# A change to a kernel

A Trainium2 kernel in raw Bass. Each change is traced through the code before it is run; then its result is given, and at the end why.

## The inputs

The reference program's inputs, by name, type and shape:

~~~text
x: float32 [2, 1024, 256]
ctx_1024: float32 [2, 77, 256]
g_xattn: float32 [1]
g_ffn: float32 [1]
L0_xattn_Wq: float32 [256, 256]
L0_xattn_bq: float32 [256]
L0_xattn_Wk: float32 [256, 256]
L0_xattn_bk: float32 [256]
L0_xattn_Wv: float32 [256, 256]
L0_xattn_bv: float32 [256]
L0_ffn_gamma: float32 [256]
L0_ffn_beta: float32 [256]
L0_ffn_router_w: float32 [8, 256]
L0_ffn_W1: float32 [8, 256, 1024]
L0_ffn_W2: float32 [8, 1024, 256]
~~~

## The kernel

This version passes the check below. Parts that the changes do not touch are left out, as marked.

~~~python
from contextlib import ExitStack
import concourse.bass as bass
from concourse import mybir
ALU = mybir.AluOpType
ACT = mybir.ActivationFunctionType
AX = mybir.AxisListType
F32, F16, BF16, I32 = mybir.dt.float32, mybir.dt.float16, mybir.dt.bfloat16, mybir.dt.int32
P = 128
B, S, D = 2, 1024, 256
C = 77
KD = D // P
NT = B * S // P
G = 4
NG = NT // G
E, H = 8, 1024
HC = H // P
TOP = 2
PAIRS = TOP * NT
TILES = (TOP * B * S + E * (P - 1)) // P
# ... lines 20 to 33 stand in the diff
        def sb(name, shape, dt=F32):
            return stack.enter_context(nc.sbuf_tensor(name, shape, dt))
        def sem(name):
            return stack.enter_context(nc.semaphore(name))
        u_rows = nc.dram_tensor("u_rows", [B * S, D], F32, kind="Internal").ap()
        y_rows = nc.dram_tensor("y_rows", [TRASH + 3 * P, D], F32, kind="Internal").ap()
        ps = stack.enter_context(nc.psum_tensor("ps", [P, 8, 512], F32))
        w_hi = sb("w_hi", [P, NW * CHUNK], F16)
        w_lo = sb("w_lo", [P, NW * CHUNK], F16)
        stage = sb("stage", [P, NSTAGE, CHUNK])
        xs = sb("xs", [P, NT, D])
# ... lines 45 to 51 stand in the diff
        pr = view(5120, 2 * G * C).rearrange("p (n i c) -> p n i c", n=2, i=G)
        pT = view(5760, 512)
        late_hi = w_hi[:, (NW - 2) * CHUNK:].bitcast(F32)
        late_lo = w_lo[:, (NW - 2) * CHUNK:].bitcast(F32)
        wq_sb = late_lo[:, 0:512].rearrange("p (k n) -> p k n", k=KD)
        wk_sb = late_lo[:, 512:1024].rearrange("p (k n) -> p k n", k=KD)
# ... lines 58 to 63 stand in the diff
        at_tile = view(0, PAIRS * TILES // 2, BF16).rearrange("p (k t a) -> p k t a", k=TOP, t=NT)
        coded = view(640, PAIRS * 2 * TILES // 2, BF16).rearrange("p (k t c a) -> p k t c a", k=TOP, t=NT, c=2)
        at_lane = view(1920, PAIRS * P // 2, BF16).rearrange("p (n b) -> p n b", n=PAIRS)
        tot = view(3968, E * NT).rearrange("p (e t) -> p e t", e=E)
        cum = view(4096, E * NT).rearrange("p (e t) -> p e t", e=E)
        pos = view(4224, NT * E).rearrange("p (t e) -> p t e", e=E)
        picked = view(4352, PAIRS * E).rearrange("p (k t e) -> p k t e", k=TOP, t=NT)
        ecmp = view(4608, TILES * E)[0:1].rearrange("p (a e) -> p a e", a=TILES)
        slot = view(4920, 3 * PAIRS).rearrange("p (n c) -> p n c", n=3)
        slot_i = view(5016, 3 * PAIRS, I32).rearrange("p (n c) -> p n c", n=3)
        code = view(5112, 2 * TILES).rearrange("p (n c) -> p n c", n=2)
        dstf = view(5190, 2 * TILES).rearrange("p (n c) -> p n c", n=2)
        etab_f = view(5268, TILES)[0:1]
        ug = view(0, 3 * D).rearrange("p (s d) -> p s d", s=3)
        xf = view(768, D).rearrange("p (k t) -> p k t", k=KD)
        xh = view(1024, 3 * D // 2, F16).rearrange("p (s k t) -> p s k t", s=3, k=KD)
        xl = view(1408, 3 * D // 2, F16).rearrange("p (s k t) -> p s k t", s=3, k=KD)
        hs = view(1792, H)
        hh = view(2816, H // 2, F16)
        hl = view(3328, H // 2, F16)
        ys = view(3840, 3 * D).rearrange("p (s d) -> p s d", s=3)
        ident = sb("ident", [P, P])
        before = sb("before", [P, P], BF16)
        ones_b = sb("ones_b", [P, P], BF16)
        ones_f = sb("ones_f", [P, P])
        lane_no = sb("lane_no", [P, P], BF16)
        tile_no = sb("tile_no", [P, TILES])
        choice_lane = sb("choice_lane", [P, TOP])
# ... lines 92 to 113 stand in the diff
        sel = sb("sel", [P, TOP, NT, E])
        sel_sum = sb("sel_sum", [P, NT * E], BF16)
        edge = sb("edge", [P, E + 1])
        ecnt = sb("ecnt", [P, 4, E])
        ecnt_i = sb("ecnt_i", [P, 2, E], I32)
        dst = sb("dst", [P, TILES], I32)
        src = sb("src", [P, TILES], I32)
        etab = sb("etab", [1, TILES], I32)
# ... lines 122 to 141 stand in the diff
        scattered = [sem(f"scattered{s}") for s in range(3)]
        uT_ready, xf_made, xh_made, x_ready = sem("uT_ready"), sem("xf_made"), sem("xh_made"), sem("x_ready")
        h_ready, silu_done, hT_ready = sem("h_ready"), sem("silu_done"), sem("hT_ready")
        hh_made, split_done = sem("hh_made"), sem("split_done")
# ... lines 146 to 153 stand in the diff
        y_view = y_rows[0:TRASH].rearrange("(k p t) d -> k p t d", k=TOP, p=P)
        def group(ap, g):
            return ap[g // 2, :, G * (g % 2):G * (g % 2) + G, :]
        def weight_source(n):
            e = n // 2
            if n % 2 == 0:
                return w1[e].rearrange("(k p) n -> p k n", p=P)
# ... lines 161 to 173 stand in the diff
            ap = flat[:, 1024 * n:1024 * n + 1024] if n < 6 else view(1024 * (n - 6), 1024)
            return ap.rearrange("p (i d) -> p i d", i=G)
        block = stack.enter_context(nc.Block())
        @block.sync
# ... lines 178 to 196 stand in the diff
                if n >= NSTAGE:
                    sp.wait_ge(w_hi_made, n - NSTAGE + 1)
                    sp.wait_ge(w_lo_made, n - NSTAGE + 1)
                shape = "p (k n) -> p k n"
                sp.dma_start(stage[:, n % NSTAGE].rearrange(shape, k=KD if n % 2 == 0 else HC),
                             weight_source(n)).then_inc(w_in[n % NSTAGE], 16)
            for s in range(3):
                sp.wait_ge(scattered[s], 16 * (TILES // 3))
            for g in range(NG):
                for k in range(TOP):
                    sp.dma_start(y_buf(g, k), y_view[k, :, G * g:G * g + G, :]).then_inc(y_in[g], 16)
            for g in range(NG):
                sp.wait_ge(out_made, g + 1)
                sp.dma_start(group(out_view, g), xs[:, G * g:G * g + G, :]).then_inc(out_written, 16)
            sp.wait_ge(out_written, 16 * NG)
        @block.gpsimd
        def _(pool):
            pool.memset(ident[:], 0.0).then_inc(const_chain, 1)
# ... lines 215 to 235 stand in the diff
            pool.affine_select(out=before[:], in_=before[:], compare_op=ALU.is_gt, fill=0.0, base=0,
                               pattern=[[1, P]], channel_multiplier=-1).then_inc(const_made, 1)
            def numbers(ap, pattern, base, channel):
                pool.iota(ap, pattern=pattern, base=base, channel_multiplier=channel,
                          allow_small_or_imprecise_dtypes=True).then_inc(const_made, 1)
            numbers(lane_no[:], [[1, P]], 0, 0)
            numbers(tile_no[:], [[1, TILES]], 0, 0)
            numbers(choice_lane[:], [[P, TOP]], 1, 1)
# ... lines 244 to 254 stand in the diff
                                        in_offset=bass.IndirectOffsetOnAxis(ap=src[:, col:col + 1], axis=0)
                                        ).then_inc(gathered[j % 3], 16)
            for g in range(NG):
                pool.wait_ge(u_written[g], 16)
# ... lines 259 to 269 left out
        def _(act):
            def upper(n):
                act.wait_ge(w_in[n % NSTAGE], 16 * (n // NSTAGE + 1))
                act.activation(w_hi[:, n * CHUNK:(n + 1) * CHUNK], stage[:, n % NSTAGE], ACT.Copy,
                               scale=W_SCALE).then_inc(w_hi_made, 1)
            def copy(to, of):
                act.activation(to, of, ACT.Copy).then_inc(setup_copied, 1)
            def turned_x(g):
# ... lines 278 to 283 stand in the diff
            act.wait_ge(setup_pe, 2)
            copy(wqT, ps[:, 4].rearrange("p (m d) -> p m d", m=KD))
            act.wait_ge(setup_pe, 3)
            act.wait_ge(setup_copied, 1)
            for m in range(KD):
# ... lines 289 to 324 stand in the diff
                for half in range(2):
                    part = slice(512 * half, 512 * half + 512)
                    act.wait_ge(hT_ready, j * 2 + (half + 1))
                    act.activation(hh[:, part], ps[:, 2 + half], ACT.Copy, scale=H_SCALE).then_inc(hh_made, 1)
            def step(j, s, turn):
                if not isinstance(j, int) or j > 0:
                    upper_hidden(j - 1)
                for half in range(2):
                    act.wait_ge(h_ready, j * 2 + (half + 1))
                    act.activation(hs[:, 512 * half:512 * half + 512], ps[:, half], ACT.Silu,
                                   scale=1.0 / (W_SCALE * X_SCALE)).then_inc(silu_done, 1)
                for n in late(j):
                    upper(n)
            tiles_loop(act, step)
            upper_hidden(TILES - 1)
        @block.vector
        def _(dve):
            steps = [0]
            def link(ins):
                steps[0] += 1
                ins.then_inc(dve_step, 1)
                dve.wait_ge(dve_step, steps[0])
            def lower(n):
                dve.wait_ge(w_hi_made, n + 1)
                dve.scalar_tensor_tensor(out=w_lo[:, n * CHUNK:(n + 1) * CHUNK], in0=stage[:, n % NSTAGE],
                                         scalar=W_SCALE, in1=w_hi[:, n * CHUNK:(n + 1) * CHUNK],
                                         op0=ALU.mult, op1=ALU.subtract).then_inc(w_lo_made, 1)
            def moments(g, which):
                for i in range(G):
                    ins = dve.bn_stats(stats[:, i], xs[:, G * g + i])
                link(ins)
                for i in range(G):
                    ins = dve.bn_aggr(mv[:, which, g % 2, i], stats[:, i])
                link(ins)
# ... lines 359 to 372 stand in the diff
                scores = ps[:, 2, 0:G * C].rearrange("p (i c) -> p i c", i=G)
                link(dve.tensor_reduce(small[:, 0], scores, AX.X, ALU.max))
                dve.tensor_tensor(pr[:, g % 2], scores, small[:, 0].unsqueeze(2).to_broadcast([P, G, C]),
                                  ALU.subtract).then_inc(centred, 1)
            def attend(g):
                dve.wait_ge(exped, g + 1)
                link(dve.tensor_reduce(small[:, 1], pr[:, g % 2], AX.X, ALU.add))
                link(dve.reciprocal(small[:, 2], small[:, 1]))
                if g == 0:
                    dve.wait_ge(gates_made, 1)
                link(dve.tensor_scalar(small[:, 3], small[:, 2], tg[:, 0:1], None, ALU.mult))
                dve.wait_ge(attended, g + 1)
                for i in range(G):
                    row = xs[:, G * g + i]
                    ins = dve.scalar_tensor_tensor(out=row, in0=ps[:, 4 + i // 2, D * (i % 2):D * (i % 2) + D],
                                                   scalar=small[:, 3, i:i + 1], in1=row, op0=ALU.mult, op1=ALU.add)
# ... lines 389 to 418 stand in the diff
                link(ins)
                for i in range(G):
                    ins = dve.max_index(top_no[:, G * g + i], top[:, G * g + i], lg[:, i])
                link(ins)
                for k in range(TOP):
                    ins = dve.tensor_tensor(sel[:, k, own], expert_no[:],
                                            top_no[:, own, k:k + 1].to_broadcast([P, G, E]), ALU.is_equal)
                link(ins)
# ... lines 427 to 451 stand in the diff
            link(dve.tensor_copy(tot, ps[:, 7, NT * E:2 * NT * E].rearrange("p (t e) -> p e t", e=E)))
            flat = "p e t -> p (e t)"
            link(dve.tensor_tensor_scan(cum.rearrange(flat), ones_f[:], tot.rearrange(flat), 0.0, ALU.mult, ALU.add))
            link(dve.tensor_copy(edge[:, 1:E + 1], cum[:, :, NT - 1]))
            link(dve.tensor_tensor(ecnt[:, 0], edge[:, 1:E + 1], edge[:, 0:E], ALU.subtract))
            link(dve.tensor_scalar(ecnt_i[:, 0], ecnt[:, 0], float(P - 1), None, ALU.add))
            link(dve.tensor_scalar(ecnt_i[:, 1], ecnt_i[:, 0], 7, None, ALU.arith_shift_right))
            link(dve.tensor_scalar(ecnt[:, 1], ecnt_i[:, 1], 1.0, None, ALU.max))
            link(dve.tensor_tensor_scan(ecnt[:, 2], ones_f[:, 0:E], ecnt[:, 1], 0.0, ALU.mult, ALU.add))
            link(dve.tensor_tensor(ecnt[:, 3], ecnt[:, 2], ecnt[:, 1], ALU.subtract))
            link(dve.scalar_tensor_tensor(out=ecnt[:, 3], in0=ecnt[:, 3], scalar=float(P), in1=edge[:, 0:E],
                                          op0=ALU.mult, op1=ALU.subtract))
            link(dve.tensor_tensor(cum, cum, tot, ALU.subtract))
            link(dve.tensor_tensor(cum, cum, ecnt[:, 3].unsqueeze(2).to_broadcast([P, E, NT]), ALU.add))
            link(dve.tensor_tensor(pos, ps[:, 7, 0:NT * E].rearrange("p (t e) -> p t e", e=E),
                                   cum.rearrange("p e t -> p t e"), ALU.add))
            for k in range(TOP):
                ins = dve.tensor_tensor(picked[:, k], sel[:, k], pos, ALU.mult)
            link(ins)
            link(dve.tensor_reduce(slot[:, 0], picked.rearrange("p k t e -> p (k t) e"), AX.X, ALU.add))
# ... lines 472 to 488 left out
            dve.tensor_tensor(ecmp, tile_no[0:1].unsqueeze(2).to_broadcast([1, TILES, E]),
                              ecnt[0:1, 2].unsqueeze(1).to_broadcast([1, TILES, E]), ALU.is_ge).then_inc(dve_step, 1)
# ... lines 491 to 501 left out
            dve.tensor_scalar(src[:], dst[:], B * S - 1, None, ALU.bitwise_and).then_inc(index_made, 1)
            link(dve.tensor_copy(smx[:, 0], top[:, :, 0]))
            dve.tensor_tensor(top[:], top[:], smx[:, 0].unsqueeze(2).to_broadcast([P, NT, E]), ALU.subtract).then_inc(w_centred, 1)
# ... lines 505 to 511 left out
            def prepare(j, s):
# ... lines 513 to 520 left out
                dve.tensor_tensor(xl[:, s], xf, xh[:, s], ALU.subtract).then_inc(x_ready, 1)
            def evacuate(j, s, turn):
                dve.wait_ge(y_ready, j + 1)
                if not isinstance(turn, int) or turn > 0:
                    dve.wait_ge(scattered[s], turn * 16)
                dve.tensor_copy(ys[:, s], ps[:, 7, 0:D]).then_inc(y_out, 1)
            def lower_hidden(j):
                for half in range(2):
                    part = slice(512 * half, 512 * half + 512)
                    dve.wait_ge(hh_made, j * 2 + (half + 1))
                    dve.scalar_tensor_tensor(out=hl[:, part], in0=ps[:, 2 + half], scalar=H_SCALE, in1=hh[:, part],
                                             op0=ALU.mult, op1=ALU.subtract).then_inc(split_done, 1)
            def step(j, s, turn):
                if not isinstance(j, int) or j > 1:
                    evacuate(j - 2, (s + 1) % 3, turn - (s < 2))
                if not isinstance(j, int) or j > 0:
                    lower_hidden(j - 1)
                prepare(j + 1, (s + 1) % 3)
                for n in late(j):
                    lower(n)
            prepare(0, 0)
            tiles_loop(dve, step)
# ... lines 543 to 548 stand in the diff
                    for i in range(G):
                        row = xs[:, G * g + i]
                        ins = dve.scalar_tensor_tensor(out=row, in0=y_buf(g, k)[:, i], scalar=wts[:, k, G * g + i:G * g + i + 1],
                                                       in1=row, op0=ALU.mult, op1=ALU.add)
                    if k == 0:
                        ins.then_inc(half_done, 1)
                        dve.wait_ge(half_done, g + 1)
# ... lines 556 to 563 stand in the diff
                for b in range(B):
# ... lines 565 to 574 stand in the diff
                    ins = pe.matmul(ps[:, 5, m * B * C:(m + 1) * B * C], wk_sb[:, k, m * P:(m + 1) * P], ctxT[:, k],
                                    start=(k == 0), stop=(k == KD - 1))
# ... lines 577 to 604 stand in the diff
                for i in range(G):
# ... lines 606 to 657 stand in the diff
            for n in range(PAIRS):
                if n % 8 == 0:
                    pe.wait_ge(coded_made, n // 8 + 1)
                ins = pe.matmul(ps[:, 7, 256:256 + 2 * TILES], at_lane[:, n],
                                coded[:, n // NT, n % NT].rearrange("p c a -> p (c a)"),
                                start=(n == 0), stop=(n == PAIRS - 1))
            ins.then_inc(coded_out, 1)
            def turn_rows(j, s, turn):
                pe.wait_ge(gathered[s], (turn + 1) * 16)
                if not isinstance(j, int) or j > 0:
                    pe.wait_ge(x_ready, j)
                for k in range(KD):
                    ins = pe.transpose(ps[:, 6, k * P:(k + 1) * P], ug[:, s, k * P:(k + 1) * P], ident[:])
                ins.then_inc(uT_ready, 1)
            def hidden(j, s, at):
                pe.wait_ge(x_ready, j + 1)
                if j_of(j) is not None:
                    pe.wait_ge(w_lo_made, 2 * min(j_of(j), E - 1) + 2)
# ... lines 676 to 709 left out
            def step(j, s, turn):
                turn_rows(j + 1, (s + 1) % 3, turn + (s == 2))
                if j_of(j) != 0:
                    turn_hidden(j - 1)
                if j_of(j) is None and s == 0:
                    pe.wait_ge(w_lo_made, NW)
                    known["last"] = place(j - 1)
                at = place(j)
                hidden(j, s, at)
                if j_of(j) != 0:
                    back(j - 1, known["last"])
                known["last"] = at
# ... lines 722 to 743 left out
~~~

## The check

Each version is built for the chip and then run in the instruction-level simulator with its race detector on. The run must end, and the outputs must be finite and agree with the reference within bounds. A version can fail by a data race, a semaphore race, a deadlock, NaN or inf, wrong values, a read of memory that it has not written, or a refusal by the build. The simulator fills memory that was never written with NaN and refuses most reads of bytes that still belong to an earlier tile.

## Change 1, to the kernel above

~~~diff
--- before.py
+++ after.py
@@ -20,14 +20,15 @@
 EPS = 1e-5
 TEMP = 1.5
 BETA = 1.0 / D ** 0.5
-ACT_FILL = [[0, 1], [2, 3], [4, 5], [6], [7, 8], [9]]
-DVE_FILL = [([], [0]), ([1], [2]), ([3], []), ([4], [5]), ([6], []), ([7], [8]), ([9], [])]
+ACT_FILL = [[0, 1], [2], [3, 4], [5, 6], [7, 8]]
+DVE_FILL = [[0], [1], [2, 3], [4, 5], [6, 7, 8]]
 W_SCALE, X_SCALE, H_SCALE = 64.0, 16.0, 16.0
 CHUNK = KD * H
 NW = 2 * E
 NSTAGE = 3
-EARLY = 10
-PEELED = 3
+LATE = [[9, 10], [11], [12], [13], [14], [15]]
+PEELED = len(LATE)
+WARM = 60
 TRASH = TOP * B * S
 def gated_attention_moe(nc, x, ctx, g_x, g_f, wq, bq, wk, bk, wv, bv, gamma, beta, router, w1, w2, out):
     with ExitStack() as stack:
@@ -45,7 +46,6 @@
         arena = sb("arena", [P, 7168])
         def view(start, cols, dt=F32):
             return arena[:, start:start + cols].bitcast(dt) if dt != F32 else arena[:, start:start + cols]
-        xn = view(0, G * D).rearrange("p (i d) -> p i d", i=G)
         xT = view(1024, KD * 512).rearrange("p (k t) -> p k t", k=KD)
         uT = view(2048, KD * 512).rearrange("p (k t) -> p k t", k=KD)
         ub = view(3072, 2 * G * D).rearrange("p (n i d) -> p n i d", n=2, i=G)
@@ -58,6 +58,7 @@
         wv_sb = late_lo[:, 1024:1536].rearrange("p (k n) -> p k n", k=KD)
         wqT = late_lo[:, 1536:2048].rearrange("p (m d) -> p m d", m=KD)
         ctx_sb = late_hi[:, 0:512].rearrange("p (b d) -> p b d", b=B)
+        xn = [ap.rearrange("p (i d) -> p i d", i=G) for ap in (view(0, G * D), late_lo[:, 0:G * D])]
         rows = late_hi[:, 512:768]
         ctxT = late_hi[:, 768:768 + KD * B * C].rearrange("p (k c) -> p k c", k=KD)
         kT = late_hi[:, 1088:1088 + KD * B * C].rearrange("p (k c) -> p k c", k=KD)
@@ -92,22 +93,27 @@
         expert_no = sb("expert_no", [P, G, E])
         ttile_no = sb("ttile_no", [P, NT])
         trash_row = sb("trash_row", [P, TILES])
-        expo = sb("expo", [P, 3 * G])
-        bv_sb = sb("bv_sb", [1, D])
-        g_sb = sb("g_sb", [1, 2])
+        expo = sb("expo", [P, G])
+        vectors = sb("vectors", [P, D + 2 + B * C + E])
+        bv_sb, g_sb = vectors[:, 0:D], vectors[:, D:D + 2]
+        s_bias = vectors[:, D + 2:D + 2 + B * C]
+        r_bias = vectors[:, D + 2 + B * C:]
         tg = sb("tg", [P, 2])
         cols = sb("cols", [P, KD, 12])
         v_sb = sb("v_sb", [P, B * D])
         gk = sb("gk", [P, KD, B * C])
-        s_bias = sb("s_bias", [1, B * C])
         rg = sb("rg", [P, KD, E])
-        r_bias = sb("r_bias", [1, E])
         gb16 = sb("gb16", [P, KD, 2])
         stats = sb("stats", [P, G, 6])
         mv = sb("mv", [P, 2, 2, G, 2])
-        powin = sb("powin", [P, 3, 3 * G])
-        powout = sb("powout", [P, 3, 3 * G])
-        small = sb("small", [P, 5, G])
+        var1 = sb("var1", [P, 2, G])
+        rstd1 = sb("rstd1", [P, 2, G])
+        var2 = sb("var2", [P, 2, NG, G])
+        rstd2 = sb("rstd2", [P, 2, NG, G])
+        less_mean = sb("less_mean", [P, NG, G])
+        u_bias = sb("u_bias", [P, NG, G])
+        res_scale = sb("res_scale", [P, 3, NG, G])
+        small = sb("small", [P, 4, G])
         lg = sb("lg", [P, G, E])
         top = sb("top", [P, NT, E])
         top_no = sb("top_no", [P, NT, E], mybir.dt.uint32)
@@ -122,20 +128,23 @@
         smx = sb("smx", [P, 2, NT])
         wts = sb("wts", [P, TOP, NT])
         x_in = [sem(f"x_in{g}") for g in range(NG)]
-        small_in, w_in = sem("small_in"), [sem(f"w_in{n}") for n in range(NSTAGE)]
+        rows_in, wq_in, wk_in, wv_in, vectors_in = (sem(n) for n in ("rows_in", "wq_in", "wk_in", "wv_in", "vectors_in"))
+        w_in = [sem(f"w_in{n}") for n in range(NSTAGE)]
         const_made, const_chain = sem("const_made"), sem("const_chain")
         w_hi_made, w_lo_made = sem("w_hi_made"), sem("w_lo_made")
-        setup_pe, setup_copied, gates_in = sem("setup_pe"), sem("setup_copied"), sem("gates_in")
+        setup_pe, setup_copied, vectors_made = sem("setup_pe"), sem("setup_copied"), sem("vectors_made")
         ident_made, gates_made = sem("ident_made"), sem("gates_made")
         stats1, pow1, xn_made = sem("stats1"), sem("pow1"), sem("xn_made")
         x_turned, xT_made = sem("x_turned"), sem("xT_made")
         scored, centred, exped = sem("scored"), sem("centred"), sem("exped")
         p_turned, pT_made, attended = sem("p_turned"), sem("pT_made"), sem("attended")
-        summed, x2_made, stats2, pow2, u_made, res_made = (sem(n) for n in ("summed", "x2_made", "stats2", "pow2", "u_made", "res_made"))
+        x2_made, stats2, pow_chain, pow2, pow3, u_made = (sem(n) for n in ("x2_made", "stats2", "pow_chain", "pow2", "pow3", "u_made"))
+        warm_made, res_coded = sem("warm_made"), sem("res_coded")
         u_written = [sem(f"u_written{g}") for g in range(NG)]
         u_turned, uT_made = sem("u_turned"), sem("uT_made")
         logits_done, logits_read, ranked = sem("logits_done"), sem("logits_read"), sem("ranked")
         counted, coded_made, coded_out, index_made = (sem(n) for n in ("counted", "coded_made", "coded_out", "index_made"))
+        res_made = sem("res_made")
         w_centred, w_exped = sem("w_centred"), sem("w_exped")
         dve_step = sem("dve_step")
         gathered = [sem(f"gathered{s}") for s in range(3)]
@@ -146,8 +155,8 @@
         y_ready, y_out = sem("y_ready"), sem("y_out")
         y_in = [sem(f"y_in{g}") for g in range(NG)]
         half_done, out_made, out_written = sem("half_done"), sem("out_made"), sem("out_written")
-        N_SMALL = 10
-        N_CONST = 12
+        N_ROWS, N_VECTORS = 6, 3
+        N_CONST = 10
         x_view = x.rearrange("b (p i) d -> b p i d", p=P)
         out_view = out.rearrange("b (p i) d -> b p i d", p=P)
         u_view = u_rows.rearrange("(p t) d -> p t d", p=P)
@@ -161,13 +170,12 @@
             return w2[e].rearrange("(c p) n -> p c n", p=P)
         def tiles_loop(eng, step):
             for j in range(PEELED):
-                step(j, j, 0)
+                step(j, j % 3, j // 3)
             with eng.Fori(0, (TILES - PEELED) // 3) as i:
                 for t in range(3):
-                    step(i * 3 + (3 + t), t, i + 1)
+                    step(i * 3 + (PEELED + t), t, i + PEELED // 3)
         def late(j):
-            first = EARLY + 2 * j
-            return range(first, min(first + 2, NW)) if isinstance(j, int) else range(0)
+            return LATE[j] if isinstance(j, int) else []
         def y_buf(g, k):
             n = 2 * g + k
             flat = stage[:].rearrange("p s n -> p (s n)")
@@ -178,19 +186,10 @@
         def _(sp):
             def load_x(g):
                 sp.dma_start(xs[:, G * g:G * g + G, :], group(x_view, g)).then_inc(x_in[g], 16)
-            def load_small(dst_, src_):
-                sp.dma_start(dst_, src_).then_inc(small_in, 16)
             load_x(0)
-            load_small(ctx_sb[0:C], ctx.rearrange("b c d -> c b d"))
-            load_small(rows[0:1], bq.unsqueeze(0))
-            load_small(rows[1:2], bk.unsqueeze(0))
-            load_small(rows[2:3], gamma.unsqueeze(0))
-            load_small(rows[3:4], beta.unsqueeze(0))
-            load_small(rows[4:12], router)
+            for w_sb, w, landed in ((wk_sb, wk, wk_in), (wq_sb, wq, wq_in), (wv_sb, wv, wv_in)):
+                sp.dma_start(w_sb, w.rearrange("(k p) n -> p k n", p=P)).then_inc(landed, 16)
             load_x(1)
-            for w_sb, w in ((wq_sb, wq), (wk_sb, wk), (wv_sb, wv)):
-                load_small(w_sb, w.rearrange("(k p) n -> p k n", p=P))
-            load_small(bv_sb[:], bv.unsqueeze(0))
             for g in range(2, NG):
                 load_x(g)
             for n in range(NW):
@@ -215,21 +214,26 @@
             pool.wait_ge(const_chain, 1)
             pool.affine_select(out=ident[:], in_=ident[:], compare_op=ALU.not_equal, fill=1.0, base=0,
                                pattern=[[-1, P]], channel_multiplier=1).then_inc(ident_made, 1)
-            pool.memset(expo[:, 0:2 * G], -0.5).then_inc(const_made, 1)
-            pool.memset(expo[:, 2 * G:3 * G], 0.5).then_inc(const_made, 1)
-            pool.wait_ge(const_made, 2)
+            pool.memset(vectors[:], 0.0).then_inc(vectors_made, 1)
+            pool.memset(ones_b[:], 1.0).then_inc(warm_made, 1)
+            pool.wait_ge(vectors_made, 1)
+            pool.dma_start(bv_sb[0:1], bv.unsqueeze(0)).then_inc(vectors_in, 16)
+            pool.dma_start(g_sb[0:1, 0:1], g_x.unsqueeze(0)).then_inc(vectors_in, 16)
+            pool.dma_start(g_sb[0:1, 1:2], g_f.unsqueeze(0)).then_inc(vectors_in, 16)
+            pool.memset(expo[:], -0.5).then_inc(const_made, 1)
+            pool.memset(ones_f[:], 1.0).then_inc(const_made, 1)
+            pool.wait_ge(const_made, 1)
             def power_x(g):
                 pool.wait_ge(stats1, g + 1)
-                pool.tensor_tensor(powout[:, g % 2, 0:G], powin[:, g % 2, 0:G], expo[:, 0:G], ALU.pow).then_inc(pow1, 1)
+                pool.tensor_tensor(rstd1[:, g % 2], var1[:, g % 2], expo[:], ALU.pow).then_inc(pow1, 1)
             def power_x2(g):
                 pool.wait_ge(stats2, g + 1)
-                pool.tensor_tensor(powout[:, 2], powin[:, 2], expo[:], ALU.pow).then_inc(pow2, 1)
+                pool.tensor_tensor(rstd2[:, 0, g], var2[:, 0, g], expo[:], ALU.pow).then_inc(pow_chain, 1)
+                pool.wait_ge(pow_chain, g + 1)
+                pool.tensor_tensor(u_bias[:, g], less_mean[:, g], rstd2[:, 0, g], ALU.mult).then_inc(pow2, 1)
+                pool.tensor_tensor(rstd2[:, 1, g], var2[:, 1, g], expo[:], ALU.pow).then_inc(pow3, 1)
             power_x(0)
-            pool.memset(ones_f[:], 1.0).then_inc(const_made, 1)
-            pool.dma_start(g_sb[:, 0:1], g_x.unsqueeze(0)).then_inc(gates_in, 16)
-            pool.dma_start(g_sb[:, 1:2], g_f.unsqueeze(0)).then_inc(gates_in, 16)
             power_x(1)
-            pool.memset(ones_b[:], 1.0).then_inc(const_made, 1)
             pool.memset(edge[:, 0:1], 0.0).then_inc(const_made, 1)
             pool.memset(before[:], 1.0).then_inc(const_chain, 1)
             pool.wait_ge(const_chain, 2)
@@ -244,11 +248,10 @@
             numbers(ttile_no[:], [[1, NT]], 0, 0)
             numbers(expert_no[:], [[0, G], [1, E]], 0, 0)
             numbers(trash_row[:].rearrange("p (n r) -> p n r", r=3), [[0, TILES // 3], [P, 3]], TRASH + NT, 1)
-            power_x(2)
-            for t in range(2, NG + 2):
-                power_x2(t - 2)
-                if t + 1 < NG:
-                    power_x(t + 1)
+            for t in range(NG):
+                if t + 2 < NG:
+                    power_x(t + 2)
+                power_x2(t)
             def gather(j):
                 col = min(j, TILES - 1)
                 pool.indirect_dma_start(out=ug[:, j % 3], out_offset=None, in_=u_rows,
@@ -278,6 +281,14 @@
                 act.wait_ge(x_turned, g + 1)
                 for k in range(KD):
                     act.activation(xT[:, k], ps[:, k], ACT.Copy).then_inc(xT_made, 1)
+            def load_rows(to, of):
+                act.dma_start(to, of).then_inc(rows_in, 16)
+            load_rows(ctx_sb[0:C], ctx.rearrange("b c d -> c b d"))
+            load_rows(rows[0:1], bq.unsqueeze(0))
+            load_rows(rows[1:2], bk.unsqueeze(0))
+            load_rows(rows[2:3], gamma.unsqueeze(0))
+            load_rows(rows[3:4], beta.unsqueeze(0))
+            load_rows(rows[4:12], router)
             act.wait_ge(setup_pe, 1)
             copy(cols[:].rearrange("p k n -> p (k n)"), ps[:, 7, 0:24])
             copy(ctxT, ps[:, 6, 0:KD * B * C].rearrange("p (k c) -> p k c", k=KD))
@@ -289,36 +300,52 @@
                 act.activation(kT[:, m], ps[:, 5, m * B * C:(m + 1) * B * C], ACT.Identity,
                                bias=cols[:, m, 1:2]).then_inc(setup_copied, 1)
             turned_x(0)
+            act.wait_ge(setup_pe, 4)
+            copy(gk[:], ps[:, 4, 0:KD * B * C].rearrange("p (k c) -> p k c", k=KD))
+            act.wait_ge(vectors_made, 1)
+            copy(s_bias[0:1], ps[0:1, 7, 32:32 + B * C])
+            copy(r_bias[0:1], ps[0:1, 7, 200:208])
             for k in range(KD):
                 act.activation(rg[:, k], cols[:, k, 4:12], ACT.Copy, scale=cols[:, k, 2:3]).then_inc(setup_copied, 1)
             act.activation(gb16[:], cols[:, :, 2:4], ACT.Copy, scale=X_SCALE).then_inc(setup_copied, 1)
-            act.wait_ge(setup_pe, 4)
-            copy(gk[:], ps[:, 4, 0:KD * B * C].rearrange("p (k c) -> p k c", k=KD))
             act.wait_ge(setup_pe, 5)
-            copy(s_bias[:], ps[0:1, 7, 32:32 + B * C])
-            copy(r_bias[:], ps[0:1, 7, 200:208])
             copy(v_sb[0:C], ps[0:C, 3])
-            act.activation(tg[:], ps[:, 7, 210:212], ACT.Tanh).then_inc(gates_made, 1)
-            for n in ACT_FILL[0]:
-                upper(n)
-            for t in range(1, NG + 2):
-                if 1 <= t <= NG:
-                    g = t - 1
-                    act.wait_ge(centred, g + 1)
-                    act.activation(pr[:, g % 2], pr[:, g % 2], ACT.Exp, scale=BETA).then_inc(exped, 1)
-                    act.wait_ge(p_turned, g + 1)
-                    act.activation(pT[0:C], ps[0:C, 3], ACT.Copy).then_inc(pT_made, 1)
-                if t >= 2:
-                    g = t - 2
-                    act.wait_ge(u_made, g + 1)
-                    act.dma_start(u_view[:, G * g:G * g + G, :], ub[:, g % 2]).then_inc(u_written[g], 16)
-                    act.wait_ge(u_turned, g + 1)
-                    for k in range(KD):
-                        act.activation(uT[:, k], ps[:, k], ACT.Copy).then_inc(uT_made, 1)
-                if t < NG:
-                    turned_x(t)
+            act.activation(tg[:], ps[:, 5, 400:402], ACT.Tanh).then_inc(gates_made, 1)
+            def norm_u(g):
+                act.wait_ge(pow2, g + 1)
+                if g >= 2:
+                    act.wait_ge(u_written[g - 2], 16)
+                for i in range(G):
+                    ins = act.activation(ub[:, g % 2, i], xs[:, G * g + i], ACT.Identity, bias=u_bias[:, g, i:i + 1],
+                                         scale=rstd2[:, 0, g, i:i + 1])
+                ins.then_inc(u_made, 1)
+            def turned_u(g):
+                act.wait_ge(u_made, g + 1)
+                act.dma_start(u_view[:, G * g:G * g + G, :], ub[:, g % 2]).then_inc(u_written[g], 16)
+                act.wait_ge(u_turned, g + 1)
+                for k in range(KD):
+                    act.activation(uT[:, k], ps[:, 6 + k], ACT.Copy).then_inc(uT_made, 1)
+            for t in range(NG):
                 for n in ACT_FILL[t]:
                     upper(n)
+                if t >= 1:
+                    norm_u(t - 1)
+                act.wait_ge(centred, t + 1)
+                act.activation(pr[:, t % 2], pr[:, t % 2], ACT.Exp, scale=BETA).then_inc(exped, 1)
+                if t >= 1:
+                    turned_u(t - 1)
+                act.wait_ge(p_turned, t + 1)
+                act.activation(pT[0:C], ps[0:C, 3], ACT.Copy).then_inc(pT_made, 1)
+                if t + 1 < NG:
+                    turned_x(t + 1)
+            for n in ACT_FILL[NG]:
+                upper(n)
+            norm_u(NG - 1)
+            turned_u(NG - 1)
+            act.wait_ge(res_coded, 1)
+            for t in range(NT):
+                act.activation(xs[:, t], xs[:, t], ACT.Identity, bias=res_scale[:, 2, t // G, t % G:t % G + 1],
+                               scale=res_scale[:, 1, t // G, t % G:t % G + 1]).then_inc(res_made, 1)
             act.wait_ge(w_centred, 1)
             act.activation(top[:], top[:], ACT.Exp, scale=1.0 / TEMP).then_inc(w_exped, 1)
             def upper_hidden(j):
@@ -359,14 +386,16 @@
             def variance_x(g):
                 dve.wait_ge(x_in[g], 16)
                 moments(g, 0)
-                dve.tensor_scalar(powin[:, g % 2, 0:G], mv[:, 0, g % 2, :, 1], EPS, None, ALU.add).then_inc(stats1, 1)
+                dve.tensor_scalar(var1[:, g % 2], mv[:, 0, g % 2, :, 1], EPS, None, ALU.add).then_inc(stats1, 1)
             def norm_x(g):
-                if g >= 1:
-                    dve.wait_ge(x_turned, g)
+                if g == 1:
+                    dve.wait_ge(setup_pe, 3)
+                if g >= 2:
+                    dve.wait_ge(x_turned, g - 1)
                 dve.wait_ge(pow1, g + 1)
                 for i in range(G):
-                    ins = dve.tensor_scalar(xn[:, i], xs[:, G * g + i], mv[:, 0, g % 2, i, 0:1],
-                                            powout[:, g % 2, i:i + 1], ALU.subtract, ALU.mult)
+                    ins = dve.tensor_scalar(xn[g % 2][:, i], xs[:, G * g + i], mv[:, 0, g % 2, i, 0:1],
+                                            rstd1[:, g % 2, i:i + 1], ALU.subtract, ALU.mult)
                 ins.then_inc(xn_made, 1)
             def centre(g):
                 dve.wait_ge(scored, g + 1)
@@ -389,30 +418,14 @@
                 ins.then_inc(x2_made, 1)
                 dve.wait_ge(x2_made, g + 1)
                 moments(g, 1)
-                var = mv[:, 1, g % 2, :, 1]
-                dve.tensor_scalar(powin[:, 2, 0:G], var, EPS, None, ALU.add)
-                for n in (1, 2):
-                    ins = dve.tensor_scalar(powin[:, 2, n * G:(n + 1) * G], var, 1.0 + EPS, EPS * EPS, ALU.mult, ALU.add)
-                ins.then_inc(stats2, 1)
-            def norm_x2(g):
-                dve.wait_ge(pow2, g + 1)
-                if g >= 2:
-                    dve.wait_ge(u_written[g - 2], 16)
-                for i in range(G):
-                    ins = dve.tensor_scalar(ub[:, g % 2, i], xs[:, G * g + i], mv[:, 1, g % 2, i, 0:1],
-                                            powout[:, 2, G + i:G + i + 1], ALU.subtract, ALU.mult)
-                ins.then_inc(u_made, 1)
-                link(dve.scalar_tensor_tensor(out=small[:, 4], in0=powout[:, 2, 0:G], scalar=tg[:, 1:2],
-                                              in1=powout[:, 2, 2 * G:3 * G], op0=ALU.mult, op1=ALU.mult))
-                for i in range(G):
-                    row = xs[:, G * g + i]
-                    ins = dve.scalar_tensor_tensor(out=row, in0=ub[:, g % 2, i], scalar=small[:, 4, i:i + 1], in1=row,
-                                                   op0=ALU.mult, op1=ALU.add)
-                link(ins)
+                mean, var = mv[:, 1, g % 2, :, 0], mv[:, 1, g % 2, :, 1]
+                dve.tensor_scalar(var2[:, 0, g], var, 1.0 + EPS, EPS * EPS, ALU.mult, ALU.add)
+                dve.tensor_scalar(less_mean[:, g], mean, -1.0, None, ALU.mult)
+                dve.tensor_scalar(var2[:, 1, g], var, EPS, None, ALU.add).then_inc(stats2, 1)
             def choose(g):
                 own = slice(G * g, G * g + G)
                 dve.wait_ge(logits_done, g + 1)
-                dve.tensor_copy(lg[:], ps[:, 6, 0:G * E].rearrange("p (i e) -> p i e", i=G)).then_inc(logits_read, 1)
+                dve.tensor_copy(lg[:], ps[:, 3, 0:G * E].rearrange("p (i e) -> p i e", i=G)).then_inc(logits_read, 1)
                 dve.wait_ge(logits_read, g + 1)
                 for i in range(G):
                     ins = dve.max(top[:, G * g + i], lg[:, i])
@@ -427,25 +440,29 @@
                 dve.tensor_tensor(sel_sum[:, G * E * g:G * E * (g + 1)].rearrange("p (i e) -> p i e", i=G),
                                   sel[:, 0, own], sel[:, 1, own], ALU.add).then_inc(ranked, 1)
             variance_x(0)
-            for t in range(NG + 3):
-                if 2 <= t < NG + 2:
-                    attend(t - 2)
-                if t + 1 < NG:
-                    variance_x(t + 1)
-                if 1 <= t <= NG:
-                    centre(t - 1)
-                for n in DVE_FILL[t][0]:
+            variance_x(1)
+            norm_x(0)
+            norm_x(1)
+            for t in range(NG):
+                centre(t)
+                if t + 2 < NG:
+                    variance_x(t + 2)
+                for n in DVE_FILL[t]:
                     lower(n)
-                if 2 <= t < NG + 2:
-                    norm_x2(t - 2)
-                if t < NG:
-                    norm_x(t)
-                for n in DVE_FILL[t][1]:
-                    lower(n)
-                if t == 3:
+                if t + 2 < NG:
+                    norm_x(t + 2)
+                attend(t)
+                if t == 1:
                     dve.wait_ge(const_made, N_CONST)
-                if t >= 3:
-                    choose(t - 3)
+                if t >= 1:
+                    choose(t - 1)
+            dve.wait_ge(pow3, NG)
+            link(dve.tensor_scalar(res_scale[:, 0], rstd2[:, 1], tg[:, 1:2], None, ALU.mult))
+            dve.tensor_scalar(res_scale[:, 1], res_scale[:, 0], 1.0, None, ALU.add)
+            dve.tensor_tensor(res_scale[:, 2], res_scale[:, 0], less_mean[:], ALU.mult).then_inc(res_coded, 1)
+            for n in DVE_FILL[NG]:
+                lower(n)
+            choose(NG - 1)
             for g in (NG - 2, NG - 1):
                 dve.wait_ge(u_written[g], 16)
             dve.wait_ge(counted, 1)
@@ -543,6 +560,7 @@
             evacuate(TILES - 2, (TILES - 2) % 3, (TILES - 2) // 3)
             lower_hidden(TILES - 1)
             evacuate(TILES - 1, (TILES - 1) % 3, (TILES - 1) // 3)
+            dve.wait_ge(res_made, NT)
             for g in range(NG):
                 dve.wait_ge(y_in[g], 16 * TOP)
                 for k in range(TOP):
@@ -556,8 +574,13 @@
                 ins.then_inc(out_made, 1)
         @block.tensor
         def _(pe):
+            def keep_warm(times):
+                for _ in range(times):
+                    pe.matmul(ps[:, 2, 0:P], ones_b[:], ones_b[:], start=True, stop=True)
+            pe.wait_ge(warm_made, 1)
+            keep_warm(WARM)
             pe.wait_ge(ident_made, 1)
-            pe.wait_ge(small_in, 16 * N_SMALL)
+            pe.wait_ge(rows_in, 16 * N_ROWS)
             for k in range(KD):
                 pe.transpose(ps[:, 7, 12 * k:12 * k + 12], rows[0:12, k * P:(k + 1) * P], ident[0:12, 0:12])
             for k in range(KD):
@@ -565,10 +588,12 @@
                     n = (k * B + b) * C
                     ins = pe.transpose(ps[:, 6, n:n + C], ctx_sb[0:C, b, k * P:(k + 1) * P], ident[0:C, 0:C])
             ins.then_inc(setup_pe, 1)
+            pe.wait_ge(wq_in, 16)
             for m in range(KD):
                 for k in range(KD):
                     ins = pe.transpose(ps[:, 4, (m * KD + k) * P:(m * KD + k + 1) * P], wq_sb[:, k, m * P:(m + 1) * P], ident[:])
             ins.then_inc(setup_pe, 1)
+            pe.wait_ge(wk_in, 16)
             pe.wait_ge(setup_copied, 2)
             for m in range(KD):
                 for k in range(KD):
@@ -577,28 +602,30 @@
             ins.then_inc(setup_pe, 1)
             def turn_x(g):
                 pe.wait_ge(xn_made, g + 1)
-                if g >= 2:
-                    pe.wait_ge(uT_made, KD * (g - 1))
                 for i in range(G):
                     for k in range(KD):
-                        ins = pe.transpose(ps[:, k, i * P:(i + 1) * P], xn[:, i, k * P:(k + 1) * P], ident[:])
+                        ins = pe.transpose(ps[:, k, i * P:(i + 1) * P], xn[g % 2][:, i, k * P:(k + 1) * P], ident[:])
                 ins.then_inc(x_turned, 1)
             def score(g):
-                pe.wait_ge(xT_made, KD * (g + 1))
                 if g >= 1:
                     pe.wait_ge(centred, g)
-                for i in range(G):
-                    o = ps[:, 2, i * C:(i + 1) * C]
-                    b = g // 2
+                b = g // 2
+                pe.matmul(ps[:, 2, 0:G * C].rearrange("p (i c) -> p i c", i=G), ones_f[:],
+                          s_bias[:, b * C:(b + 1) * C].unsqueeze(1).to_broadcast([P, G, C]), start=True, stop=False)
+                pe.wait_ge(xT_made, KD * (g + 1))
+                for i in range(G):
                     for k in range(KD):
-                        pe.matmul(o, xT[:, k, i * P:(i + 1) * P], gk[:, k, b * C:(b + 1) * C], start=(k == 0), stop=False)
-                    ins = pe.matmul(o, ones_f[0:1, :], s_bias[:, b * C:(b + 1) * C], start=False, stop=True)
+                        ins = pe.matmul(ps[:, 2, i * C:(i + 1) * C], xT[:, k, i * P:(i + 1) * P],
+                                        gk[:, k, b * C:(b + 1) * C], start=False, stop=(i == G - 1 and k == KD - 1))
                 ins.then_inc(scored, 1)
-            def attend(g):
+            def turn_p(g):
                 pe.wait_ge(exped, g + 1)
+                if g >= 2:
+                    pe.wait_ge(logits_read, g - 1)
                 for i in range(G):
                     ins = pe.transpose(ps[0:C, 3, i * P:(i + 1) * P], pr[:, g % 2, i], ident[:])
                 ins.then_inc(p_turned, 1)
+            def attend(g):
                 pe.wait_ge(pT_made, g + 1)
                 if g >= 1:
                     pe.wait_ge(x2_made, g)
@@ -606,52 +633,60 @@
                     ins = pe.matmul(ps[:, 4 + i // 2, D * (i % 2):D * (i % 2) + D], pT[0:C, i * P:(i + 1) * P],
                                     v_sb[0:C, (g // 2) * D:(g // 2 + 1) * D], start=True, stop=True)
                 ins.then_inc(attended, 1)
+            def turn_u(g):
+                pe.wait_ge(u_made, g + 1)
+                for k in range(KD):
+                    for i in range(G):
+                        ins = pe.transpose(ps[:, 6 + k, i * P:(i + 1) * P], ub[:, g % 2, i, k * P:(k + 1) * P], ident[:])
+                ins.then_inc(u_turned, 1)
             def route(g):
-                pe.wait_ge(u_made, g + 1)
-                pe.wait_ge(xT_made, KD * min(g + 2, NG))
-                for i in range(G):
-                    for k in range(KD):
-                        ins = pe.transpose(ps[:, k, i * P:(i + 1) * P], ub[:, g % 2, i, k * P:(k + 1) * P], ident[:])
-                ins.then_inc(u_turned, 1)
-                pe.wait_ge(uT_made, KD * (g + 1))
                 if g >= 1:
                     pe.wait_ge(logits_read, g)
-                for i in range(G):
-                    o = ps[:, 6, i * E:(i + 1) * E]
+                o = ps[:, 3, 0:G * E]
+                pe.matmul(o.rearrange("p (i e) -> p i e", i=G), ones_f[:], r_bias.unsqueeze(1).to_broadcast([P, G, E]),
+                          start=True, stop=False)
+                pe.wait_ge(uT_made, KD * (g + 1))
+                for i in range(G):
                     for k in range(KD):
-                        pe.matmul(o, uT[:, k, i * P:(i + 1) * P], rg[:, k], start=(k == 0), stop=False)
-                    ins = pe.matmul(o, ones_f[0:1, :], r_bias[:], start=False, stop=True)
+                        ins = pe.matmul(o[:, i * E:(i + 1) * E], uT[:, k, i * P:(i + 1) * P], rg[:, k],
+                                        start=False, stop=(i == G - 1 and k == KD - 1))
                 ins.then_inc(logits_done, 1)
             turn_x(0)
             pe.wait_ge(setup_copied, 5)
             for k in range(KD):
                 for m in range(KD):
-                    ins = pe.matmul(ps[:, 4, k * B * C:(k + 1) * B * C], wqT[:, m, k * P:(k + 1) * P], kT[:, m],
-                                    start=(m == 0), stop=(m == KD - 1))
-            ins.then_inc(setup_pe, 1)
-            pe.wait_ge(const_made, 3)
+                    pe.matmul(ps[:, 4, k * B * C:(k + 1) * B * C], wqT[:, m, k * P:(k + 1) * P], kT[:, m],
+                              start=(m == 0), stop=(m == KD - 1))
             for m in range(KD):
                 pe.matmul(ps[0:1, 7, 32:32 + B * C], cols[:, m, 0:1], kT[:, m], start=(m == 0), stop=(m == KD - 1))
             for k in range(KD):
-                pe.matmul(ps[0:1, 7, 200:208], cols[:, k, 3:4], cols[:, k, 4:12], start=(k == 0), stop=(k == KD - 1))
+                ins = pe.matmul(ps[0:1, 7, 200:208], cols[:, k, 3:4], cols[:, k, 4:12], start=(k == 0), stop=(k == KD - 1))
+            ins.then_inc(setup_pe, 1)
+            pe.wait_ge(const_made, 2)
+            pe.wait_ge(setup_copied, 7)
+            score(0)
+            pe.wait_ge(wv_in, 16)
+            pe.wait_ge(vectors_in, 16 * N_VECTORS)
             for b in range(B):
                 for k in range(KD):
                     pe.matmul(ps[0:C, 3, b * D:(b + 1) * D], ctxT[:, k, b * C:(b + 1) * C], wv_sb[:, k],
                               start=(k == 0), stop=False)
-                pe.matmul(ps[0:C, 3, b * D:(b + 1) * D], ones_f[0:1, 0:C], bv_sb[:], start=False, stop=True)
-            pe.wait_ge(gates_in, 32)
-            pe.matmul(ps[:, 7, 210:212], ones_f[0:1, :], g_sb[:], start=True, stop=True).then_inc(setup_pe, 1)
+                pe.matmul(ps[0:C, 3, b * D:(b + 1) * D], ones_f[:, 0:C], bv_sb, start=False, stop=True)
+            pe.matmul(ps[:, 5, 400:402], ones_f[:], g_sb, start=True, stop=True).then_inc(setup_pe, 1)
             pe.wait_ge(setup_copied, 12)
-            score(0)
-            for t in range(1, NG + 2):
-                if t <= NG:
-                    attend(t - 1)
-                if t >= 2:
-                    route(t - 2)
-                if t < NG:
-                    turn_x(t)
-                    score(t)
             pe.wait_ge(gates_made, 1)
+            for t in range(NG):
+                if t >= 1:
+                    turn_u(t - 1)
+                turn_p(t)
+                attend(t)
+                if t >= 1:
+                    route(t - 1)
+                if t + 1 < NG:
+                    turn_x(t + 1)
+                    score(t + 1)
+            turn_u(NG - 1)
+            route(NG - 1)
             pe.wait_ge(ranked, NG)
             pe.matmul(ps[:, 7, 0:NT * E], before[:], sel_sum[:], start=True, stop=True)
             pe.matmul(ps[:, 7, NT * E:2 * NT * E], ones_b[:], sel_sum[:], start=True, stop=True).then_inc(counted, 1)
~~~

### Trace

1. The diff in order.
- Constants: new fill lists; `LATE` with `PEELED` 6; `WARM` 60.
- `xn` becomes two buffers, the second on `late_lo[:, 0:1024]`.
- `vectors` packs the bias rows; `powin`/`powout` split into `var1`, `rstd1`, `var2`, `rstd2`, `less_mean`, `u_bias`, `res_scale`.
- New semaphores; `N_ROWS` 6, `N_VECTORS` 3, `N_CONST` 10.
- `tiles_loop` turns; SP and ACT loads; Pool constants and powers.
- ACT takes over `norm_u` and the residual scaling; `uT` moves to banks 6 and 7, logits to bank 3, gates to bank 5.
- DVE and PE loops reordered; biases enter first, as full-height matmuls.

2. Space, in bytes per partition. `w_hi` and `w_lo` take 131072, `stage` 24576, `xs` 16384, `arena` 28672: 200704. The small tensors: 1956 through `choice_lane`, 2044 for `expert_no` to `vectors`, 3464 for `tg` to `gb16`, 928 for `stats` to `small` (640 of it new), 2468 for `lg` to `edge`, 916 for the rest: 11776. The sum is 212480; rounding each to 32 adds about 160. The Trainium skill's SBUF page gives about 208 KiB usable, 212992. It fits, with a thin margin.

3. Tile loop. `TILES` = 5112 // 128 = 39; 39 - 6 = 33, eleven trips. Peeled j = 5 gives s 2, turn 1; the first looped j = 6 gives t 0, turn `i + PEELED // 3` = 2; the last is j = 38, turn 12. `evacuate(1, 1, 0)` at j = 3 skips its wait, and `evacuate(3, 0, 1)` at j = 5 waits for 16 on `scattered[0]`. All consistent.

4. Does the weight ring of three lock? Chunk n's load needs `w_hi_made` and `w_lo_made` at n - 2. ACT at t = 2 does `upper(3)`, `upper(4)`, needing `lower(0)`, `lower(1)`, from DVE t = 0 and 1. At t = 3, chunks 5 and 6 need `lower(3)`, from t = 2. At the end 7 and 8 need `lower(5)`, from t = 3. Conversely DVE at t = 2 does `lower(3)` and ACT starts t = 2 with `upper(3)`. `LATE` continues at 9. `hidden(5)` needs 12, met by `lower(11)` at step 1; the looped wait for `NW` is met by `lower(15)` at step 5. No cycle.

5. Does `xn[1]` overwrite `wq_sb` and `wk_sb` in use? `norm_x(1)` waits `setup_pe` 3, after the `wq` transposes and the `wk` matmuls; that chain needs no DVE work. `wv_sb` and `wqT` start at 1024 and 1536, outside. `lower(14)` comes at step 4, long after `turn_x(3)`. `norm_x(2)` and `norm_x(3)` wait `x_turned` 1 and 2, the right buffer each.

6. `vectors`: rows 1 to 127 enter the full-height products. `pool.memset(vectors[:], 0.0)` precedes the DMAs by `vectors_made`, and ACT waits the same before writing `s_bias[0:1]`, `r_bias[0:1]`. PE waits `vectors_in` 48 before using `bv_sb`, `g_sb`. So every row is zero but the first, and ones times it gives the bias.

7. `setup_copied` order: cols 1, ctxT 2, wqT 3, kT 4 and 5, gk 6, `s_bias` 7, `r_bias` 8, rg 9 and 10, gb16 11, v 12. The PE waits of 5, 7 and 12 match their uses. `const_made`: expo 1, `ones_f` 2, edge 3, before 4, six iotas to 10. Pool's wait of 1 covers expo, PE's wait of 2 covers `ones_f`. `rows_in` gets six DMAs, 96.

8. Accumulation. In `score`, the bias matmul has `start=True` over 308 columns of bank 2, later ones `start=False` on 77-column parts. By the Trainium skill's PSUM page the first clears the bank's bits and sets those of its columns, so later matmuls add. The old per-tile starts are gone, so no start clears a partial sum. `route` does the same in bank 3. The warm matmuls use bank 2 earlier on the same queue, whose PSUM writes land in issue order.

9. Bank 3 has three users. `turn_p(0)` follows `setup_copied` 12, so v has been read. `route(0)` follows `attend(1)`, which waited `pT_made` 2, so ACT's read is over. `turn_p(2)` waits `logits_read` 1, `turn_p(3)` waits 2: the logits of two groups back are read. Could `choose(t-1)` meet ACT's next pT read? That follows `turn_p(t+1)`, which waits `logits_read` t. Closed.

10. Banks 6 and 7: `turn_u(g)` follows `route(g-1)`, which waited `uT_made` 2g; `turn_u(0)` follows `setup_copied` 12, so the bias rows in bank 7 were copied. Bank 5: the gate matmul follows `setup_copied` 5, and `attend(0)` follows the `gates_made` wait. Banks 0 and 1: `score(g)` waits `xT_made` before `turn_x(g+1)`. `xT` and `uT` are rewritten only after a transpose queued behind their PE readers.

11. Small buffers. `power_x(2)` rewrites `rstd1[0]` after `stats1` 3, which DVE raises after `norm_x(0)`. `variance_x(2)` rewrites `var1[0]` after `norm_x(0)` had waited `pow1` 1. `u_bias` follows `pow_chain`. `var2`, `rstd2`, `less_mean` have one slot per group. `norm_u(g)` waits `pow2` and `u_written[g - 2]`; PE's reading of that `ub` slot was covered by ACT's earlier `u_turned` wait.

12. Waits across one trip, t = 1. PE `turn_u(0)` needs `norm_u(0)`, which needs `power_x2(0)`, behind `power_x(2)`, whose `stats1` 3 DVE raised at t = 0. ACT's exp needs `centre(1)`, which needs `score(1)` from PE's t = 0. PE `route(0)` needs `uT_made`, before ACT's pT wait. DVE `choose(0)` comes after `attend(1)`. At the end `res_scale` needs `pow3` 4, before `choose(3)`, and ACT waits `res_coded` only after `turned_u(3)`. No circle.

13. Residual values. Old: u times tg times (var+eps)^-0.5 times the root of the second variance, which is (x - mean)·tg·(var+eps)^-0.5. New: x·(1+r) - r·mean with r = tg·`rstd2[:, 1]`, equal. ACT writes `xs` in place after its own `norm_u` reads; DVE waits `res_made` 16 before the final sums. Identity with pointer bias and scale is within what ScalarE takes.

14. The arena's reuse by routing follows `choose(3)`, hence `logits_done` 4 and all PE reads, and the `u_written` waits. Left-out Pool, `prepare` and `place` lines are not judged.

15. No fault stands. The riskiest new access is DVE's write of `xn[1]` over the projection weights, closed by `dve.wait_ge(setup_pe, 3)`; next comes bank 3, closed by `logits_read`. The remaining doubts are the thin SBUF margin and the one start over several parts. The forecast is a pass.

Verdict before the run: it passes the check (chance of passing: 80 in 100).

### Result

The version passed the check.

## Why change 1 passed

A near version failed with a data race:

~~~text
PsumBankConflict: PSUM bank conflict (core 0): PE WRITE(ps) and the earlier DVE READ(ps) both use PSUM bank 3, partitions 0-31, and nothing orders them: the earlier instruction is DVE instruction #163 and engine PE is only synchronized with DVE instructions through #162.
Prior Instruction I-997 : DVE TensorCopy wait:S[logits_done]>=3 out=[dt.float32@lg_set:[[32, 128], [1, 32]]] in=[dt.float32@ps_set+1536:[[4096, 128], [1, 32]]]  update:S[logits_read]++1
[cut]
~~~

From that version to this one:

~~~diff
--- before.py
+++ after.py
@@ -641,4 +641,6 @@
                 ins.then_inc(u_turned, 1)
             def route(g):
+                if g >= 1:
+                    pe.wait_ge(logits_read, g)
                 o = ps[:, 3, 0:G * E]
                 pe.matmul(o.rearrange("p (i e) -> p i e", i=G), ones_f[:], r_bias.unsqueeze(1).to_broadcast([P, G, E]),
~~~

The place where the near version broke is PSUM bank 3, which now holds both the turned probabilities and the logits. PE's next bias matmul in `route` must not meet DVE's `dve.tensor_copy(lg[:], ps[:, 3, 0:G * E]...)` in `choose`.

For groups 1 and 2 the wait in `turn_p` also covers this: `turn_p(2)` waits `logits_read` 1 before `route(1)`, and `turn_p(3)` waits 2 before `route(2)`. After the loop `turn_u(NG - 1)` and `route(NG - 1)` come with no `turn_p` before them. `turn_u(3)` waits `u_made` 4, which rests on DVE's `stats2` 4, raised in `attend(3)`; `choose(2)` comes after that. Only `pe.wait_ge(logits_read, g)` in `route`, with g = 3, orders the read.

The near version lacks that line. Its message names the DVE copy that waits `logits_done` 3, which is `choose(2)`, in bank 3, with PE synchronized only through #162, one instruction short of #163. The PE write is not named, but PE's first write to bank 3 after `route(2)` is `route(3)`'s bias matmul.

The deciding rule, that two engines may not use one bank and quadrant unordered, stands in the message and in the Trainium skill's PSUM page. The earlier kernel had the same wait, over bank 6.

The trace in hindsight. The forecast was right. Recounted, one phrase of step 1 is too broad: the score and router biases enter first, but the bias of v still enters last, with `start=False, stop=True`. Step 9 came nearest to deciding it: it found three users of bank 3 and the `turn_p` waits of 1 and 2. From there it turned only to ACT's next pT read, however. The `turn_p` waits do not reach `choose(2)` against `route(3)`, and the wait inside `route` that does was never quoted; step 15 credits only `logits_read` in general.

The pass settles the two doubts left open in step 15: 212480 bytes plus rounding fitted, and one start over several column parts was accepted with values within bounds. Step 14 set the left-out lines aside. The chip was not run.

To carry over. When a PSUM bank gains a second use in a pipelined loop, check the last group separately: a wait in one use that covers the other inside the loop may have no counterpart after it.
